# A change to a kernel

A Trainium2 kernel in raw Bass. Each change is traced through the code before it is run; then its result is given, and at the end why.

## The inputs

From the reference program:

~~~python
kernel_name = 'mk_decoder_preln_d4_seqx_r8_a0a6e4'
~~~

The reference program's inputs, by name, type and shape:

~~~text
x: float32 [16, 128, 128]
ctx_1024: float32 [16, 128, 128]
fside_SxS2_0: float32 [128, 128]
L0_attn_W_attn: float32 [128, 384]
L0_attn_W_proj: float32 [128, 128]
L0_xattn_ifgate_w: float32 [16, 384]
L0_xattn_ifgate_b: float32 [16]
L0_xattn_outnorm_w: float32 [128]
L0_ffn_w_gate: float32 [128, 8]
L0_ffn_w_noise: float32 [128, 8]
L0_ffn_Wd: float32 [8, 128, 64]
L0_ffn_bd: float32 [8, 64]
L0_ffn_Wu: float32 [8, 64, 128]
L0_ffn_bu: float32 [8, 128]
L1_attn_rotation_params: float32 [16, 8]
L1_attn_entangle_params: float32 [16, 8]
L1_xattn_ln_g: float32 [128]
L1_xattn_ln_b: float32 [128]
L1_xattn_cln_g: float32 [128]
L1_xattn_cln_b: float32 [128]
L1_xattn_Wq: float32 [128, 1024]
L1_xattn_Wkv: float32 [128, 128]
L1_xattn_Wo: float32 [1024, 128]
L1_xattn_Wff1: float32 [128, 1024]
L1_xattn_Wff2: float32 [512, 128]
L1_ffn_W1: float32 [512, 128]
L1_ffn_b1: float32 [512]
L1_ffn_W2: float32 [128, 512]
L1_ffn_b2: float32 [128]
L1_ffn_scale: float32 []
L2_attn_W_in: float32 [128, 512]
L2_attn_conv_w: float32 [256, 1, 4]
L2_attn_conv_b: float32 [256]
L2_attn_W_x: float32 [256, 96]
L2_attn_W_dt: float32 [64, 256]
L2_attn_b_dt: float32 [256]
L2_attn_A_log: float32 [256, 16]
L2_attn_D_param: float32 [256]
L2_attn_W_out: float32 [256, 128]
L2_xattn_W_q: float32 [128, 1024]
L2_xattn_W_k: float32 [128, 1024]
L2_xattn_W_v: float32 [128, 1024]
L2_xattn_W_out: float32 [1024, 128]
L2_xattn_b_out: float32 [128]
L2_ffn_w_gate: float32 [352, 128]
L2_ffn_w_up: float32 [352, 128]
L2_ffn_w_down: float32 [128, 352]
L3_attn_Wq: float32 [128, 512]
L3_attn_bq: float32 [512]
L3_attn_Wk: float32 [128, 512]
L3_attn_bk: float32 [512]
L3_attn_Wv: float32 [128, 512]
L3_attn_bv: float32 [512]
L3_attn_Wo: float32 [512, 128]
L3_attn_bo: float32 [128]
L3_attn_alpha: float32 [8, 64]
L3_attn_aug_param: float32 [1, 8, 64]
L3_attn_ln_scale: float32 [128]
L3_attn_ln_bias: float32 [128]
L3_xattn_w: float32 [1, 1, 128]
L3_xattn_u: float32 [1, 1, 128]
L3_ffn_gate_w: float32 [14, 128]
L3_ffn_w1: float32 [14, 128, 256]
L3_ffn_b1: float32 [14, 256]
L3_ffn_w2: float32 [14, 256, 128]
L3_ffn_b2: float32 [14, 128]
~~~

## The kernel

This version passes the check below. Parts that the changes do not touch are left out, as marked.

~~~python
from contextlib import ExitStack
import numpy as np
import concourse.bass as bass
from concourse import mybir
from concourse.alu_op_type import AluOpType as ALU
F32 = mybir.dt.float32
BF16 = mybir.dt.bfloat16
U32 = mybir.dt.uint32
I32 = mybir.dt.int32
ACT = mybir.ActivationFunctionType
AX = mybir.AxisListType
P = 128
NB = 16
D = 128
QUAD = 4
NQ = NB // QUAD
TOK = NB * P
QT = QUAD * P
FP4 = 16
FP4_LINKS = 8
# ... lines 21 to 34 stand in the diff
    "l2_ffn": dict(wg=(128, 384), wu=(128, 384), wd=(128, 352)),
    "l3_attn": dict(wq=(128, 512), wk=(128, 512), wv=(128, 512), bq=(128, 4), bk=(128, 4), bv=(128, 4),
                    wo=(128, 512), bo=(1, 128), alpha=(128, 4), aug=(128, 4), ln_scale=(128, 128),
                    ln_bias=(128, 128), heads=(128, 32)),
    "l3_rwkv": dict(w=(128, 1), u=(128, 1)),
    "l3_moe": dict(gate=(128, 14), w1=(128, 3584), b1=(128, 28), w2=(128, 3584), b2=(14, 128)),
}
EARLY = ("l0_attn", "l0_mlstm", "l0_moe", "l1_attn", "l1_xattn", "l1_ffn")
def spans(group):
    at, out = 0, {}
    for name, (rows, cols) in LAYOUT[group].items():
# ... lines 46 to 48 left out
def full(G, group, name):
    _, lo, hi = spans(group)[0][name]
    return G.pack[group][:, lo:hi]
def whole(x):
    return isinstance(x, int)
def after(eng, sem, value):
    if whole(value) and value <= 0:
        return
    eng.wait_ge(sem, value)
def heads4(ap):
    return ap.rearrange("p (h k) -> p h k", h=4)
def along(ap, shape):
    return ap.unsqueeze(len(ap.shape)).broadcast_to(shape)
def bodies(eng, body):
    body(0, 0)
    with eng.Fori(0, NB // 2 - 1) as i:
        body(i, 1)
        body(i, 2)
    body(0, NB - 1)
    body(0, NB)
class Scope:
    def __init__(self, nc, G, tag):
        self.nc, self.G, self.tag, self.stack, self.sems = nc, G, tag, ExitStack(), []
# ... lines 72 to 77 left out
    def sb(self, name, shape, dt=F32):
        return self.stack.enter_context(self.nc.sbuf_tensor(f"{self.tag}_{name}", shape, dt))
    def sem(self, name):
        handle = self.nc.alloc_semaphore(f"{self.tag}_{name}")
        self.sems.append(handle)
        return handle
    def block(self):
        return self.stack.enter_context(self.nc.Block())
def clear_spent(nc, G, sp, spent):
    numbers = sorted(handle.num for handle in spent)
    start = 0
    for n in range(1, len(numbers) + 1):
        if n == len(numbers) or numbers[n] != numbers[n - 1] + 1:
            sp.sem_clear(range(numbers[start], numbers[n - 1] + 1))
            start = n
    G.cleared += spent
class Link:
    def __init__(self, eng, sem, base=0):
        self.eng, self.sem, self.base, self.n = eng, sem, base, 0
    def __call__(self, ins):
        self.n += 1
        ins.then_inc(self.sem, 1)
        self.eng.wait_ge(self.sem, self.base + self.n)
    def note(self, ins):
        self.n += 1
        ins.then_inc(self.sem, 1)
    def catch(self):
        self.eng.wait_ge(self.sem, self.base + self.n)
def row_stats(nc, s, src, eps, twice=False):
    HALF = NB // 2
    st = s.sb("st", [P, NB, 2, 3])
    small = s.sb("small", [P, 4, NB])
# ... lines 110 to 114 left out
    own_pool = s.sem("rstd_own")
    own, ready, rstd, exponent = s.sem("stats_own"), s.sem("var_ready"), s.sem("rstd"), s.sem("exponent")
    def stats_of(dve, half):
# ... lines 118 to 122 left out
        both, apart, spread, apart2 = (small[:, n, bs] for n in range(4))
# ... lines 124 to 130 left out
        nc.vector.tensor_scalar(ve[:, bs], apart2, 1.0 / D, eps, ALU.mult, ALU.add).then_inc(ready, 1)
# ... lines 132 to 150 left out
def variances(nc, dve, own, done, G, bs, eps, twice):
    st, both, apart, spread = (G.st[:, bs], *(G.spread[:, n, bs] for n in range(3)))
    link = Link(dve, own)
    link.note(nc.vector.tensor_tensor(apart, st[:, :, 0, 1], st[:, :, 1, 1], ALU.subtract))
    link.note(nc.vector.tensor_tensor(both, st[:, :, 0, 1], st[:, :, 1, 1], ALU.add))
    link(nc.vector.tensor_tensor(spread, st[:, :, 0, 2], st[:, :, 1, 2], ALU.add))
    link.note(nc.vector.tensor_scalar(G.mean[:, bs], both, 0.5, None, ALU.mult))
    link(nc.vector.tensor_tensor(apart, apart, apart, ALU.mult))
    link(nc.vector.scalar_tensor_tensor(apart, apart, D / 4, spread, ALU.mult, ALU.add))
    if twice:
        link(nc.vector.tensor_scalar(G.var[:, bs], apart, 1.0 / D, None, ALU.mult))
    nc.vector.tensor_scalar(G.rs[:, bs], apart, 1.0 / D, eps, ALU.mult, ALU.add).then_inc(done, 1)
def scales(nc, pool, own, done, G, bs, eps, twice):
# ... lines 164 to 177 left out
class Ahead:
    def __init__(self, nc, G, s, first=NB - QUAD, twice=False, eps=1e-5):
        self.nc, self.G, self.first, self.twice, self.eps = nc, G, first, twice, eps
        self.seen, self.own, self.own_pool = s.sem("ahead_seen"), s.sem("ahead_own"), s.sem("ahead_own_pool")
        self.ready, self.scaled = s.sem("ahead_ready"), s.sem("ahead_scaled")
        self.applied = 0
        G.begun = self
    def stats(self, b):
        self.nc.vector.bn_stats(self.G.st[:, b, :, :].rearrange("p a c -> p (a c)"), self.G.x[:, b, :]).then_inc(self.seen, 1)
    def variances(self, dve):
        dve.wait_ge(self.seen, self.first)
        variances(self.nc, dve, self.own, self.ready, self.G, slice(0, self.first), self.eps, self.twice)
    def scales(self, pool):
        pool.wait_ge(self.ready, 1)
        scales(self.nc, pool, self.own_pool, self.scaled, self.G, slice(0, self.first), self.eps, self.twice)
    def apply(self, eng, ops, n):
        eng.wait_ge(self.scaled, 1)
        for b in range(self.applied, self.applied + n):
            normal(ops, self.G, b)
        self.applied += n
# ... lines 198 to 208 left out
        self.nc, self.G, self.first, self.applied, self.twice, self.eps = nc, G, begun.first, begun.applied, begun.twice, begun.eps
        self.own, self.own_pool, self.ready, self.scaled = (s.sem(n) for n in ("rest_own", "rest_own_pool", "rest_ready", "rest_scaled"))
        self.normed = s.sem("rest_normed0"), s.sem("rest_normed1")
        self.bs = slice(self.first, NB)
    def variances(self, dve):
        variances(self.nc, dve, self.own, self.ready, self.G, self.bs, self.eps, self.twice)
    def scales(self, pool):
        pool.wait_ge(self.ready, 1)
        scales(self.nc, pool, self.own_pool, self.scaled, self.G, self.bs, self.eps, self.twice)
# ... lines 218 to 231 left out
def layernorm(nc, G, tag, weights, src=None, outT=None, eps=1e-5, gT=None, bT=None, also=None, also_act=None,
              also_pool=None, fetch=None, more=(), twice=False):
# ... lines 234 to 236 left out
        src, begun, G.begun = (lambda b: G.x[:, b, :]), G.begun, None
    first, G.started = not G.started, True
    spent, G.spent = G.spent, []
    for handle in G.cleared:
        nc.release_semaphore(handle)
    G.cleared = []
# ... lines 243 to 248 left out
        block = s.block()
        @block.sync
        def _(sp):
            if fetch:
                for group in EARLY:
                    sp.wait_ge(G.loaded[group], 16)
                sp.dma_start(G.pack[fetch], G.aps[fetch]).then_inc(G.loaded[fetch], 16)
            clear_spent(nc, G, sp, spent)
            for group in (weights, *more) if weights else ():
                sp.wait_ge(G.loaded[group], 16)
# ... lines 259 to 283 left out
        def _(pool):
            if first:
                nc.gpsimd.memset(G.neg_half[:], -0.5)
            if begun is None:
                for half in range(2):
                    rstd_of(pool, half)
            else:
                rest.early(pool, nc.gpsimd, 1)
                rest.scales(pool)
                rest.late(pool, nc.gpsimd, 1)
            if also_pool:
                also_pool(pool)
        @block.tensor
        def _(pe):
            if first:
                pe.wait_ge(G.loaded["const"], 16)
            for q in range(NQ):
                if begun is None:
                    pe.wait_ge(normed, QUAD * (q + 1))
                else:
                    rest.wait_normed(pe, q)
                for j in range(QUAD):
                    mm = nc.tensor.transpose(G.ps[:, q, j * P:(j + 1) * P], G.xn[:, q * QUAD + j, :], G.c["ident"])
                mm.then_inc(turned, 1)
# ... lines 308 to 322 left out
        self.tag, self.kvT, self.w, self.proj, self.own_keys, self.b_out, self.bias = tag, kvT, w, proj, own_keys, b_out, bias
        self.ahead = ahead
# ... lines 325 to 327 left out
def wide_attention(nc, G, cfg):
    U, DV = 4, 64
# ... lines 330 to 336 left out
    with Scope(nc, G, cfg.tag) as s:
# ... lines 338 to 340 left out
        biased = s.sb("biased", [P, 2, 512]) if cfg.bias else None
# ... lines 342 to 352 left out
        ahead = Ahead(nc, G, s) if cfg.ahead else None
        T_BANK, O_BANK, RING = 4, 5, (6, 7)
        names = [name for name, *_ in cfg.proj]
        N_Q, N_K, N_V = 2, sum(n[0] == "k" for n in names), sum(n[0] in "v" or n == "kv" for n in names)
        block = s.block()
# ... lines 358 to 420 left out
                    mm = nc.tensor.transpose(G.ps[:, T_BANK, g * P:(g + 1) * P], probs[:, t % 4, g, :], G.c["ident"])
# ... lines 422 to 448 left out
                nc.tensor.matmul(G.ps[:, T_BANK, 0:P], G.c["ones_row"], cfg.b_out, start=True, stop=True).then_inc(b_made, 1)
# ... lines 450 to 574 left out
def narrow_attention(nc, G, tag, w=None, q_scale=None):
    H, DH, U, VP = 16, 8, 2, 32
# ... lines 577 to 583 left out
    with Scope(nc, G, tag) as s:
# ... lines 585 to 601 left out
        ahead = Ahead(nc, G, s, twice=not projected)
        DONE = OUT_LAG + U * ahead.first
        O_BANK, X_BANK = 6, 7
        Q, K, V, E = (slice(n * P, (n + 1) * P) for n in range(4))
        block = s.block()
# ... lines 607 to 643 left out
                    mm = nc.tensor.transpose(T_all[:, g * P:(g + 1) * P], probs[:, t % 4, g, :], G.c["ident"])
# ... lines 645 to 671 left out
                        mm = nc.tensor.transpose(G.ps[:, X_BANK, i * P:(i + 1) * P], oT[:, b % 2, i, :], G.c["ident"])
# ... lines 673 to 693 left out
            def take(b):
                act.wait_ge(p_made, b + 1)
                after(act, scored, U * (b - 1))
                after(act, k_ready, b - 1)
                nc.scalar.copy(k_sb[:, b % 2, :], G.ps[:, X_BANK, K])
                nc.scalar.activation(q_sb[:, b % 2, :], G.ps[:, X_BANK, Q], ACT.Copy, scale=SCALE).then_inc(q_set, 1)
                after(act, summed, U * (b - 3))
                nc.scalar.copy(v_sb[:, b % 4, :, 0:DH], by_head(G.ps[:, X_BANK, V], H)).then_inc(p_taken, 1)
# ... lines 702 to 746 left out
            def add(b):
                dve.wait_ge(out_made, b + 1)
                nc.vector.tensor_tensor(G.x[:, b, :], G.x[:, b, :], G.ps[:, X_BANK, E], ALU.add).then_inc(added, 1)
            def seen(b):
                dve.wait_ge(added, b + 1)
                ahead.stats(b)
                if b + 1 == ahead.first:
                    ahead.variances(dve)
# ... lines 755 to 785 left out
        def _(pool):
# ... lines 787 to 802 left out
            for t in range(STEPS + OUT_LAG + 1):
                b, s_ = at(t)
                if projected and 0 < t <= STEPS:
                    v = t - 1
                    pool.wait_ge(row_inverted, v + 1)
                    part = probs[:, v % 4, :, :]
# ... lines 809 to 818 left out
def l1_attn(nc, G):
    w = G.w["l1_attn"]
    with Scope(nc, G, "l1_attn_in") as s:
        q_scale = s.sb("q_scale", [P, 1])
        own = s.sem("own")
        def prepare(dve):
            nc.vector.scalar_tensor_tensor(q_scale[:], w["rot"], 8 ** -0.5, w["ent"], ALU.mult, ALU.mult).then_inc(own, 1)
        layernorm(nc, G, "l1_attn", "l1_attn", also=prepare)
        narrow_attention(nc, G, "l1_attn", q_scale=q_scale[:])
class Wkv:
    def __init__(self, nc, G, s):
        self.nc, self.G, self.w = nc, G, G.w["l3_rwkv"]
# ... lines 831 to 839 left out
        self.zeroed, self.exped, self.own, self.own_set, self.summed, self.den_set, self.num_set, self.inverted, self.used = (
            s.sem("wkv_" + n) for n in (
                "zeroed", "exped", "own", "own_set", "summed", "den_set", "num_set", "inverted", "used"))
    def exponentials(self, act):
        nc, G = self.nc, self.G
# ... lines 845 to 850 left out
        nc, G = self.nc, self.G
        for rows in (self.ek, self.ekv):
# ... lines 853 to 856 left out
    def prepare(self, pool):
        self.earlier_values(pool)
        self.decay(pool)
# ... lines 860 to 868 left out
    def scan(self, dve, q):
# ... lines 870 to 872 left out
        quad = slice(q * QUAD, (q + 1) * QUAD)
# ... lines 874 to 878 left out
        for out, n in ((self.num, 0), (self.den, 1)):
            ins = nc.vector.tensor_tensor(out[:], scans[n][:, :, 0:P], scans[n + 2][:, :, 2:2 + P], ALU.add)
        ins.then_inc(self.summed, 1)
    def add_own(self, pool, q):
        nc, quad = self.nc, slice(q * QUAD, (q + 1) * QUAD)
        pool.wait_ge(self.summed, q + 1)
        nc.gpsimd.tensor_tensor(self.den[:], self.den[:], self.cur[:, quad, :], ALU.add).then_inc(self.den_set, 1)
        pool.wait_ge(self.own_set, 1)
        nc.gpsimd.tensor_tensor(self.num[:], self.num[:], self.cur_v[:, quad, :], ALU.add).then_inc(self.num_set, 1)
# ... lines 888 to 895 left out
def l1_xattn(nc, G):
    w = G.w["l1_xattn"]
    with Scope(nc, G, "l1_xattn_in") as s:
        wkv = Wkv(nc, G, s)
        layernorm(nc, G, "l1_xattn", "l1_xattn", gT=w["ln_g"], bT=w["ln_b"], twice=True, also_act=wkv.exponentials,
                  also_pool=wkv.prepare)
# ... lines 902 to 905 left out
def swiglu(nc, G, w, wkv):
    CH = 4
    with Scope(nc, G, "swiglu") as s:
        gate = s.sb("gate", [P, 2, QT])
        hidden = s.sb("hidden", [P, CH, QT])
        made, gated, multiplied, out_made, added = (s.sem(n) for n in ("made", "gated", "multiplied", "out_made", "added"))
        ahead = Ahead(nc, G, s)
        block = s.block()
        @block.tensor
        def _(pe):
            def up(q, cs):
                for c in cs:
                    after(pe, multiplied, CH * q + c - 1)
                    for bank, chunk in ((2 * (c % 2), CH + c), (2 * (c % 2) + 1, c)):
                        mm = nc.tensor.matmul(G.ps[:, bank, :], w["wff1"][:, chunk * P:(chunk + 1) * P],
                                              G.xnT[:, bass.ds(q * QUAD, QUAD), :], start=True, stop=True)
                    mm.then_inc(made, 1)
            def down(q):
                pe.wait_ge(multiplied, CH * (q + 1))
                after(pe, added, q)
                for j in range(QUAD):
                    for c in range(CH):
                        mm = nc.tensor.matmul(G.ps[:, 4, j * P:(j + 1) * P], hidden[:, c, j * P:(j + 1) * P],
                                              w["wff2"][:, c * P:(c + 1) * P], start=c == 0, stop=c == CH - 1)
                mm.then_inc(out_made, 1)
# ... lines 931 to 938 left out
        def _(act):
            with act.Fori(0, NQ) as q:
                for c in range(CH):
                    act.wait_ge(made, CH * q + c + 1)
                    if c < 2:
                        act.wait_ge(multiplied, CH * q)
                    else:
                        act.wait_ge(multiplied, CH * q + c - 1)
                    nc.scalar.activation(gate[:, c % 2, :], G.ps[:, 2 * (c % 2), :], ACT.Silu).then_inc(gated, 1)
        @block.vector
        def _(dve):
            def body(q):
# ... lines 951 to 963 left out
                nc.vector.tensor_tensor(x, x, heads4(G.ps[:, 4, :]), ALU.add).then_inc(added, 1)
# ... lines 965 to 969 left out
                ahead.stats(b)
        @block.gpsimd
        def _(pool):
            wkv.own_values(pool)
            for q in range(NQ):
                wkv.add_own(pool, q)
                if q == NQ - 1:
                    ahead.scales(pool)
# ... lines 978 to 1103 stand in the diff
        bias = s.sb("bias", [P, 16, P])
        own = s.sem("own")
        def prepare(dve):
            for i in range(16):
                nc.vector.tensor_scalar(bias[:, i, :], w["bias"], 2.0 ** -(wide_head(i // 4, i % 4) + 1), None, ALU.mult)\
                  .then_inc(own, 1)
        layernorm(nc, G, "l2_xattn", "l2_xattn", also=prepare)
        wide_attention(nc, G, Wide(
            tag="l2_xattn", kvT=G.ctxT, own_keys=True,
# ... lines 1113 to 1137 left out
def l0_moe(nc, G):
    w = G.w["l0_moe"]
    E, CH = 8, 4
    layernorm(nc, G, "l0_moe", "l0_moe")
    with Scope(nc, G, "l0_moe") as s:
        logits = s.sb("logits", [P, NB, E])
        top8 = s.sb("top8", [P, NB, 8])
        work = s.sb("work", [P, 4, NB, E])
# ... lines 1146 to 1152 left out
        sel_e, bu = full(G, "const", "sel_e"), full(G, "l0_moe", "bu")
        (scored, own, padded, shifted, exped, gates_set, turned, gatesT_set, staged, made, relued, multiplied, out_made,
         added) = (s.sem(n) for n in ("scored", "own", "padded", "shifted", "exped", "gates_set", "turned", "gatesT_set",
                                      "staged", "made", "relued", "multiplied", "out_made", "added"))
        c_turned, c_stored = s.sem("c_turned"), s.sem("c_stored")
        C_BANK = (1, 2, 3, 1)
        ahead = Ahead(nc, G, s)
        block = s.block()
        @block.tensor
        def _(pe):
# ... lines 1163 to 1169 left out
                    mm = nc.tensor.transpose(G.ps[:, C_BANK[q], j * P:(j + 1) * P], G.wkv[:, q * QUAD + j, :], G.c["ident"])
# ... lines 1171 to 1173 left out
                mm = nc.tensor.transpose(G.ps[0:E, 4 + b // 4, (b % 4) * P:(b % 4 + 1) * P], gates[:, b, :], G.c["ident"])
            mm.then_inc(turned, 1)
            pe.wait_ge(gatesT_set, 1)
            with pe.Fori(0, NQ // 2) as i:
                for k in range(2):
# ... lines 1179 to 1191 left out
                    pe.wait_ge(staged, q + 1)
# ... lines 1193 to 1201 left out
        def _(act):
            def store_context(q):
                act.wait_ge(c_turned, q + 1)
                nc.scalar.activation(G.wkv[:, q * QUAD:(q + 1) * QUAD, :], heads4(G.ps[:, C_BANK[q], :]), ACT.Identity,
                                     bias=G.w["l1_xattn"]["cln_b"], scale=G.w["l1_xattn"]["cln_g"]).then_inc(c_stored, 1)
# ... lines 1207 to 1216 left out
            with act.Fori(0, NQ // 2) as i:
                for k in range(2):
                    q = 2 * i + k
                    for c in range(CH):
# ... lines 1221 to 1223 left out
                        nc.scalar.activation(hidden[:, c % 2, :], G.ps[:, 2 * (c % 2), :], ACT.Relu,
                                             bias=w["bd"][:, c:c + 1]).then_inc(relued, 1)
# ... lines 1226 to 1255 left out
        def _(pool):
            nc.gpsimd.memset(gatesT[:], 0.0).then_inc(padded, 1)
            nc.gpsimd.memset(gatesT_q[:], 0.0).then_inc(padded, 1)
            pool.wait_ge(gatesT_set, 1)
            with pool.Fori(0, NQ // 2) as i:
                for k in range(2):
                    q = 2 * i + k
                    pool.wait_ge(out_made, 2 * i)
                    nc.gpsimd.tensor_copy(gatesT_q[0:E, k, :].rearrange("p (b t) -> p b t", b=QUAD),
                                          gatesT[0:E, bass.ds(q * QUAD, QUAD), :]).then_inc(staged, 1)
            ahead.scales(pool)
def l0_mlstm(nc, G):
    w = G.w["l0_mlstm"]
    H, DH, CAP, EPS = 8, 16, 15.0, 5e-5
# ... lines 1270 to 1277 left out
        zeros = s.sb("zeros", [P, P])
# ... lines 1279 to 1314 left out
            nc.vector.tensor_scalar(bias15[:], w["bias"], 1.0 / CAP, None, ALU.mult)
# ... lines 1316 to 1319 left out
                link.note(nc.vector.tensor_scalar(minus[:, n, :], G.c["ident"][0:R3, 0:R3], -1.0, None, ALU.mult))
# ... lines 1321 to 1323 left out
            nc.vector.tensor_copy(thrice[:], G.c["ident"].rearrange("p (q k) -> p q k", q=NQ).unsqueeze(2)
                                  .broadcast_to([P, NQ, 3, 32]))
# ... lines 1326 to 1328 left out
        ahead = Ahead(nc, G, s, first=NB // 2)
        c_mean, c_rs, c_rstd, c_stats, c_scales = row_stats(nc, s, lambda b: context[:, b, :, :], 1e-5)
        E_BANK, S_BANK, O_BANK, R_BANK, G_BANK = (0, 1), (2, 3, 4, 5), 6, 7, (6, 7)
        block = s.block()
# ... lines 1333 to 1371 left out
            nc.tensor.transpose(G.ps[:, 6, 0:P], floor_row[:], G.c["ident"]).then_inc(cols_turned, 1)
# ... lines 1373 to 1406 left out
                    mm = nc.tensor.transpose(G.ps[:, R_BANK, at:at + P], o_sb[:, b % 2, g, :], G.c["ident"])
# ... lines 1408 to 1571 left out
def l2_mamba(nc, G):
    w = G.w["l2_mamba"]
    NS, TAPS = 16, 4
    M = 2 * NS
# ... lines 1576 to 1617 left out
        ahead = Ahead(nc, G, s)
        block = s.block()
# ... lines 1620 to 1686 left out
                nc.tensor.matmul(G.ps[:, SUM_BANK[half], :], G.c["ident"], hc[:, t % 4, half, :], start=False,
                                 stop=n == NS - 1).then_inc((sum0, sum1)[half], 1)
# ... lines 1689 to 1903 left out
            def add(q):
                dve.wait_ge(out_made, 2 * (q + 1))
                x = G.x[:, q * QUAD:(q + 1) * QUAD, :]
                nc.vector.tensor_tensor(x, x, bank4(OUT_BANK), ALU.add).then_inc(added, 1)
            for half in range(2):
                nc.vector.tensor_scalar(skip[:, half, :], G.c["ident"], w["d_skip"][:, half:half + 1], None, ALU.mult)
# ... lines 1910 to 1927 left out
                link.note(nc.vector.tensor_scalar(minus[:, n, :], G.c["ident"][0:3 * M, 0:3 * M], -1.0, None, ALU.mult))
# ... lines 1929 to 2000 left out
    scale, inverse = (m[:, 0:n] for m in small)
    blocks = lambda a: a.rearrange("p (n k) -> p n k", k=FP4)
    link(v.tensor_reduce(scale, src, AX.X, ALU.max, apply_absolute_value=True))
# ... lines 2004 to 2011 left out
def l2_ffn(nc, G):
    w = G.w["l2_ffn"]
    I = 352
    CH = [(0, 128), (128, 128), (256, 96)]
# ... lines 2016 to 2020 left out
        work = [s.sb(f"work{n}", [P, QUAD * I]) for n in range(2)]
        small = [s.sb(f"small{n}", [P, QUAD * I // FP4]) for n in range(2)]
# ... lines 2023 to 2031 left out
        ahead = Ahead(nc, G, s)
        block = s.block()
        blocks = lambda a: a.rearrange("p (n k) -> p n k", k=FP4)
# ... lines 2035 to 2072 left out
        def _(pool):
            ahead.scales(pool)
            ahead.apply(pool, nc.gpsimd, ahead.first)
# ... lines 2076 to 2088 left out
                    mm = nc.tensor.transpose(G.ps[:, 0, j * P:(j + 1) * P], xq[:, j, :], G.c["ident"])
# ... lines 2090 to 2155 left out
def l3_attn(nc, G):
    w = G.w["l3_attn"]
    H, DH, CH = 8, 64, 4
# ... lines 2159 to 2170 left out
        sel_e = full(G, "const", "sel_e")
# ... lines 2172 to 2178 left out
        small = s.sb("small", [P, 6, QUAD])
        both, apart, spread, mean, ve, rs = (small[:, n, :] for n in range(6))
# ... lines 2181 to 2187 left out
        ahead = Ahead(nc, G, s)
        Q_BANK, K_BANK, S_BANK, T_BANK, V_BANK, P_BANK, O_BANK = (0, 1), (2, 3), 4, 5, (6, 4), (7, 5), 3
        block = s.block()
# ... lines 2191 to 2208 left out
                    mm = nc.tensor.matmul(G.ps[:, O_BANK, j * P:(j + 1) * P], G.c["ones_row"], w["bo"], start=False, stop=True)
# ... lines 2210 to 2386 left out
        def _(pool):
            nc.gpsimd.memset(neg_half[:], -0.5).then_inc(exponent, 1)
            pool.wait_ge(exponent, 1)
            with pool.Fori(0, NQ) as q:
                pool.wait_ge(var_ready, q + 1)
                nc.gpsimd.tensor_tensor(rs, ve, neg_half[:], ALU.pow).then_inc(rstd, 1)
            ahead.scales(pool)
# ... lines 2394 to 2407 left out
            def seen(q):
                dve.wait_ge(added, q + 1)
                for b in range(QUAD * q, QUAD * (q + 1)):
                    ahead.stats(b)
                if QUAD * (q + 1) == ahead.first:
                    ahead.variances(dve)
# ... lines 2414 to 2426 left out
        def _(pool):
            rest.scales(pool)
            for q in range(NQ):
                quad = slice(q * QUAD, (q + 1) * QUAD)
                pool.wait_ge(gated, q + 1)
                nc.gpsimd.tensor_tensor(G.x[:, quad, :], G.x[:, quad, :], r[:, quad, :], ALU.add).then_inc(added, 1)
            ahead.scales(pool)
        @block.tensor
        def _(pe):
            for q in range(NQ):
                for j in range(QUAD):
                    mm = nc.tensor.transpose(G.ps[:, q, j * P:(j + 1) * P], G.wkv[:, q * QUAD + j, :], G.c["ident"])
                mm.then_inc(turned, 1)
        @block.scalar
        def _(act):
            for b in range(NB):
                if b in (0, LATE):
                    act.wait_ge(shifted, 1 if b == 0 else 2)
                nc.scalar.activation(r[:, b, :], G.x[:, b, :], ACT.Sigmoid, bias=shift[:, b:b + 1], scale=G.rs[:, b:b + 1])\
                  .then_inc(r_set, 1)
def l3_moe(nc, G):
    w = G.w["l3_moe"]
    E, CH = 14, 2
    layernorm(nc, G, "l3_moe", "l3_moe")
    with Scope(nc, G, "l3_moe") as s:
# ... lines 2452 to 2513 left out
        def _(pool):
            pool.wait_ge(gatesT_set, 1)
            with pool.Fori(0, NQ) as q:
                pool.wait_ge(bias_made, q)
                nc.gpsimd.tensor_copy(gates_one[:], gatesT[:, bass.ds(q * QUAD, QUAD), :]).then_inc(gated_copied, 1)
        @block.scalar
        def _(act):
# ... lines 2521 to 2525 left out
            with act.Fori(0, NQ) as q:
                for e in range(E):
                    act.wait_ge(h_made, E * q + e + 1)
                    act.wait_ge(y_made, E * q + max(e - 1, 0))
                    for c in range(CH):
                        ins = nc.scalar.activation(hidden[:, e % 2, c, :], G.ps[:, 2 * (e % 2) + c, :], ACT.Gelu,
                                                   bias=w["b1"][:, e * CH + c:e * CH + c + 1])
                    ins.then_inc(gelued, 1)
        @block.vector
        def _(dve):
# ... lines 2536 to 2552 left out
            with dve.Fori(0, NQ) as q:
# ... lines 2554 to 2561 left out
                quad = bass.ds(q * QUAD, QUAD)
                dve.wait_ge(summed, QUAD * E * (q + 1))
                dve.wait_ge(bias_made, q + 1)
                nc.vector.tensor_tensor(G.xn[:, quad, :], G.xn[:, quad, :], heads4(G.ps[:, 6, :]), ALU.add).then_inc(biased, 1)
                dve.wait_ge(biased, q + 1)
# ... lines 2567 to 2569 left out
                nc.vector.tensor_tensor(G.x[:, quad, :], G.x[:, quad, :], G.xn[:, quad, :], ALU.add).then_inc(added, 1)
def load(nc, G, aps):
    @G.first.sync
    def _(sp):
        half = NB // 2
        for n in range(2):
            sp.dma_start(G.x[:, n * half:(n + 1) * half, :], aps["x"][:, n * half:(n + 1) * half, :])\
              .then_inc(G.loaded[f"x{n}"], 16)
        for group in LAYOUT:
            if group == "l3_moe":
                continue
            sp.dma_start(G.pack[group], aps[group]).then_inc(G.loaded[group], 16)
            if group == "l0_attn":
                sp.dma_start(G.ctxT[:], aps["ctxT"]).then_inc(G.loaded["ctxT"], 16)
                sp.dma_start(G.ctx1, aps["ctx1"]).then_inc(G.loaded["ctx1"], 16)
def small_constants(nc, G, dve):
    dve.wait_ge(G.loaded["const"], 16)
# ... lines 2587 to 2591 left out
def store(nc, G, out):
    with Scope(nc, G, "store") as s:
        stored = s.sem("stored")
        block = s.block()
        @block.sync
        def _(sp):
            sp.dma_start(out, G.x[:]).then_inc(stored, 16)
            sp.wait_ge(stored, 16)
# ... lines 2600 to 2604 left out
def program(nc, aps, out, sublayers=None):
    stack = ExitStack()
    with stack:
        G = State()
        def sb(name, shape, dt=F32):
            return stack.enter_context(nc.sbuf_tensor(name, shape, dt))
# ... lines 2611 to 2626 left out
        for name in ("x0", "x1", "ctxT", "ctx1", *LAYOUT):
            G.loaded[name] = stack.enter_context(nc.semaphore(f"loaded_{name}"))
# ... lines 2629 to 2648 left out
        store(nc, G, out)
def constants():
    t = np.arange(P)
    n_values = 256 - 16 + 1
    values = 1.0 - np.power(np.linspace(0.0, 1.0, n_values, dtype=np.float32), np.float32(1.0 / np.e))
    values = np.concatenate([np.ones(15, np.float32), values.astype(np.float32)])
    back = t[:, None] - t[None, :]
    decay = np.where(back >= 0, values[np.clip(back, 0, P - 1)], 0.0)
    later = np.where(back >= 0, 0.0, NEG)
# ... lines 2658 to 2667 stand in the diff
def by_feature(v, rows=P):
    return v.reshape(-1, rows).T
def heads_of_64(w):
    return w.reshape(-1, 2, 2, 4, 64).transpose(0, 1, 3, 2, 4).reshape(-1, 1024)
def rows_of_64(w):
    return by_rows(w.reshape(2, 2, 4, 64, -1).transpose(0, 2, 1, 3, 4).reshape(1024, -1))
def rows_in_quadrants(w):
    spread = np.zeros((4, 4, 32, w.shape[1]))
# ... lines 2676 to 2679 left out
def laid_out(a):
# ... lines 2681 to 2684 left out
    L["l0_mlstm"] = dict(wg=by_rows(gates.T), bias=np.tile(a["L0_xattn_ifgate_b"].reshape(2, 8), (1, NB)).T,
                         gain=np.broadcast_to(a["L0_xattn_outnorm_w"], (P, D)))
    L["l0_moe"] = dict(wg=a["L0_ffn_w_gate"], wd=a["L0_ffn_Wd"].transpose(1, 0, 2).reshape(D, 512),
                       bd=by_feature(a["L0_ffn_bd"]), wu=by_rows(a["L0_ffn_Wu"].reshape(512, D)), bu=a["L0_ffn_bu"])
    L["l1_attn"] = dict(rot=a["L1_attn_rotation_params"].reshape(D, 1), ent=a["L1_attn_entangle_params"].reshape(D, 1))
    wkv = a["L1_xattn_Wkv"]
    L["l1_xattn"] = dict(ln_g=by_feature(a["L1_xattn_ln_g"]), ln_b=by_feature(a["L1_xattn_ln_b"]),
                         cln_g=by_feature(a["L1_xattn_cln_g"]), cln_b=by_feature(a["L1_xattn_cln_b"]),
# ... lines 2693 to 2699 stand in the diff
                         w_dt=np.concatenate([np.zeros_like(a["L2_attn_W_dt"]), a["L2_attn_W_dt"]]),
                         b_dt=by_feature(a["L2_attn_b_dt"]), a_log=by_rows(a["L2_attn_A_log"]),
                         d_skip=by_feature(a["L2_attn_D_param"]), w_out=by_rows(a["L2_attn_W_out"]))
    L["l2_xattn"] = dict(wq=heads_of_64(a["L2_xattn_W_q"]), wk=heads_of_64(a["L2_xattn_W_k"]), wv=a["L2_xattn_W_v"],
                         wo=rows_of_64(a["L2_xattn_W_out"]), b_out=a["L2_xattn_b_out"][None, :], bias=a["fside_SxS2_0"])
    rows352 = lambda m: by_rows(np.concatenate([m, np.zeros((384 - 352, D), m.dtype)]))
    L["l2_ffn"] = dict(wg=rows352(a["L2_ffn_w_gate"]), wu=rows352(a["L2_ffn_w_up"]), wd=a["L2_ffn_w_down"])
    heads = np.zeros((P, 4, 8))
# ... lines 2708 to 2715 left out
    L["l3_moe"] = dict(gate=a["L3_ffn_gate_w"].T, w1=a["L3_ffn_w1"].transpose(1, 0, 2).reshape(D, -1),
                       b1=by_feature(a["L3_ffn_b1"]), w2=by_rows(a["L3_ffn_w2"].reshape(-1, D)), b2=a["L3_ffn_b2"])
# ... lines 2718 to 2744 left out
~~~

## The check

Each version is built for the chip and then run in the instruction-level simulator with its race detector on. The run must end, and the outputs must be finite and agree with the reference within bounds. A version can fail by a data race, a semaphore race, a deadlock, NaN or inf, wrong values, a read of memory that it has not written, or a refusal by the build. The simulator fills memory that was never written with NaN and refuses most reads of bytes that still belong to an earlier tile.

## Change 1, to the kernel above

~~~diff
--- before.py
+++ after.py
@@ -21,14 +21,14 @@
 NEG = -1.0e30
 LAYOUT = {
     "const": dict(ident=(128, 128), mask_qk=(128, 128), mask_kq=(128, 128), decay=(128, 128),
-                  heads=(128, 16), heads16=(128, 8), sel_e=(8, 512), pairs=(128, 8), rows3=(128, 32), pair16=(128, 2)),
+                  heads=(128, 16), heads16=(128, 8), sel_e=(8, 512), low=(128, 56), rows3=(128, 32), pair16=(128, 2)),
     "l0_attn": dict(wq=(128, 128), wk=(128, 128), wv=(128, 128), wo=(128, 512)),
     "l0_mlstm": dict(wg=(128, 48), bias=(128, 2), gain=(128, 128)),
     "l0_moe": dict(wg=(128, 8), wd=(128, 512), bd=(128, 4), wu=(128, 512), bu=(8, 128)),
     "l1_attn": dict(rot=(128, 1), ent=(128, 1)),
     "l1_xattn": dict(ln_g=(128, 1), ln_b=(128, 1), cln_g=(128, 1), cln_b=(128, 1), wq=(128, 1024), wkk=(128, 128),
                      wv=(128, 64), wo=(128, 1024), wff1=(128, 1024), wff2=(128, 512)),
-    "l1_ffn": dict(w1=(128, 512), b1=(128, 4), w2=(128, 512), b2=(1, 128), scale=(128, 1)),
+    "l1_ffn": dict(w1=(128, 512), b1=(128, 4), w2=(128, 512), b2=(128, 128), scale=(128, 1)),
     "l2_mamba": dict(w_in=(128, 512), conv_w=(128, 8), conv_b=(128, 2), w_x=(128, 256), w_bc=(128, 192), w_dt=(128, 256),
                      b_dt=(128, 2), a_log=(128, 32), d_skip=(128, 2), w_out=(128, 256)),
     "l2_xattn": dict(wq=(128, 1024), wk=(128, 1024), wv=(128, 1024), wo=(128, 1024), b_out=(1, 128), bias=(128, 128)),
@@ -978,126 +978,155 @@
                 wkv.divide(pool, q)
 def l1_ffn(nc, G):
     w = G.w["l1_ffn"]
-    K = 32
-    layernorm(nc, G, "l1_ffn", "l1_ffn")
+    CH = ROWS = 4
+    DIAG, FOURS, OWN, QUARTER = (G.c["low"][:, lo:hi] for lo, hi in ((0, 4), (4, 8), (8, 24), (24, 56)))
     with Scope(nc, G, "l1_ffn") as s:
-        moved = s.sb("moved", [K, NB, D])
-        odd = s.sb("odd", [P, 2, D])
-        even1 = s.sb("even1", [P, 2, 512])
-        even2 = s.sb("even2", [P, 2, 512])
-        w1 = s.sb("w1", [P, 2, 512])
-        w2 = s.sb("w2", [P, 2, 512])
-        hT = s.sb("hT", [P, 2, 512])
-        zeroed, padded, shifted, staged, low1, low2, w1_set, w2_set, h_made, gelued, out_made, added = (
-            s.sem(n) for n in ("zeroed", "padded", "shifted", "staged", "low1", "low2", "w1_set", "w2_set", "h_made", "gelued",
-                               "out_made", "added"))
+        odd_at = s.sb("odd_at", [P, NB, ROWS, 32])
+        even_at = s.sb("even_at", [P, NB, 32])
+        near = s.sb("near", [P, QUAD, P])
+        even = s.sb("even", [P, P])
+        even_rows = s.sb("even_rows", [P, 2, QUAD, P])
+        z = s.sb("z", [P, P])
+        hT = s.sb("hT", [P, 2, CH, QT])
+        cleared, placed, biased, prepared, near_set, even_set, rows_set, h_made, gelued, z_made, z_set, out_made, added = (
+            s.sem(n) for n in ("cleared", "placed", "biased", "prepared", "near_set", "even_set", "rows_set", "h_made", "gelued",
+                               "z_made", "z_set", "out_made", "added"))
         n_blocks = spans("l2_ffn")[1] // FP4
-        work = [s.sb(f"work{n}", [P, n_blocks * FP4]) for n in range(2)]
-        small = [s.sb(f"small{n}", [P, n_blocks]) for n in range(2)]
+        part = n_blocks // 2
+        work = [s.sb(f"work{n}", [P, part * FP4]) for n in range(2)]
+        small = [s.sb(f"small{n}", [P, part]) for n in range(2)]
         fp4_own, w_rounded = s.sem("fp4_own"), s.sem("w_rounded")
+        def clear(pool):
+            nc.gpsimd.memset(odd_at[:], 0.0).then_inc(cleared, 1)
+            nc.gpsimd.memset(even_at[:], 0.0).then_inc(cleared, 1)
+        layernorm(nc, G, "l1_ffn", "l1_ffn", also_pool=clear)
         ahead = Ahead(nc, G, s)
+        OUT = 4, 7
+        near_ps, (even_ps, rows_ps, z_ps) = G.ps[:, 5, :], (G.ps[:, 6, n * P:(n + 1) * P] for n in range(3))
         block = s.block()
-        @block.sync
-        def _(sp):
-            sp.dma_start(moved[1:K, :, :], G.xn[0:K - 1, :, :]).then_inc(shifted, 16)
         @block.gpsimd
         def _(pool):
-            nc.gpsimd.memset(moved[0:1, :, :], 0.0).then_inc(zeroed, 1)
-            pool.wait_ge(zeroed, 1)
-            pool.wait_ge(shifted, 16)
-            pool.wait_ge(padded, 3)
-            def body(i, k):
-                b, slot = 2 * i + k, k % 2
-                if whole(b) and b >= NB:
-                    return
-                after(pool, low2, b - 1)
-                nc.gpsimd.tensor_copy(odd[0:K, slot, :], G.xn[0:K, b, :])
-                nc.gpsimd.tensor_tensor(even1[0:K, slot, :].rearrange("p (i a) -> p i a", i=4),
-                                        moved[:, b, :].unsqueeze(1).broadcast_to([K, 4, D]),
-                                        along(G.c["pairs"][0:K, 0:4], [K, 4, D]), ALU.mult)
-                nc.gpsimd.tensor_tensor(
-                    even2[0:K, slot, :].rearrange("k (r i p) -> k r i p", r=4, i=4),
-                    moved[:, b, :].rearrange("k (p r) -> k r p", r=4).unsqueeze(2).broadcast_to([K, 4, 4, 32]),
-                    along(G.c["pairs"][0:K, 4:8], [K, 4, 32]).unsqueeze(1).broadcast_to([K, 4, 4, 32]),
-                    ALU.mult).then_inc(staged, 1)
-            for b in range(NB):
-                body(0, b)
-                if b == NB - 2:
-                    ahead.scales(pool)
+            pool.wait_ge(cleared, 2)
+            for q in range(NQ):
+                quad = slice(q * QUAD, (q + 1) * QUAD)
+                nc.gpsimd.tensor_tensor(even_at[:, quad, 0:16].rearrange("p b (i r) -> p b i r", r=ROWS),
+                                        along(G.xnT[:, quad, 9:16:2], [P, QUAD, 4, ROWS]),
+                                        FOURS.unsqueeze(1).unsqueeze(1).broadcast_to([P, QUAD, 4, ROWS]), ALU.mult).then_inc(placed, 1)
+                for r in range(ROWS):
+                    ins = nc.gpsimd.tensor_copy(odd_at[:, quad, r, r:r + 13:4], G.xnT[:, quad, 10:17:2])
+                ins.then_inc(placed, 1)
+                x = G.x[:, quad, :]
+                nc.gpsimd.tensor_tensor(x, x, w["b2"].unsqueeze(1).broadcast_to([P, QUAD, P]), ALU.add).then_inc(biased, 1)
+            ahead.scales(pool)
+            ahead.apply(pool, nc.gpsimd, 4)
         @block.tensor
         def _(pe):
-            def body(i, k):
-                b, slot = 2 * i + k, k % 2
-                now, before = not whole(b) or b < NB, not whole(b) or b > 0
-                if now:
-                    pe.wait_ge(staged, b + 1)
-                    after(pe, w1_set, b)
-                    nc.tensor.matmul(G.ps[:, 0, :], odd[:, slot, :], even1[:, slot, :], start=True, stop=True)\
-                      .then_inc(low1, 1)
-                    after(pe, w2_set, b)
-                    nc.tensor.matmul(G.ps[:, 1, :], odd[:, slot, :], even2[:, slot, :], start=True, stop=True)\
-                      .then_inc(low2, 1)
-                if before:
-                    pe.wait_ge(gelued, b)
-                    after(pe, added, b - 1)
-                    for c in range(4):
-                        nc.tensor.matmul(G.ps[:, 4, 0:P], hT[:, 1 - slot, c * P:(c + 1) * P],
-                                         w2[:, 1 - slot, c * P:(c + 1) * P], start=c == 0, stop=False)
-                    nc.tensor.matmul(G.ps[:, 4, 0:P], G.c["ones_row"], w["b2"], start=False, stop=True).then_inc(out_made, 1)
-                if now:
-                    pe.wait_ge(w1_set, b + 1)
-                    after(pe, gelued, b - 1)
-                    for c in range(4):
-                        mm = nc.tensor.matmul(G.ps[:, 2 + slot, c * P:(c + 1) * P], w1[:, slot, c * P:(c + 1) * P],
-                                              G.xnT[:, b, :], start=True, stop=True)
-                    mm.then_inc(h_made, 1)
-            bodies(pe, body)
+            def prepare(q):
+                pe.wait_ge(placed, 2 * q + 1)
+                after(pe, near_set, q)
+                after(pe, even_set, q)
+                after(pe, rows_set, q)
+                quad = slice(q * QUAD, (q + 1) * QUAD)
+                for c in range(CH):
+                    nc.tensor.matmul(near_ps[32 * c:32 * c + QUAD, :], G.xnT[:, quad, 2 + 2 * c], G.xnT[:, quad, :], start=True, stop=True)
+                for c in range(CH):
+                    nc.tensor.matmul(even_ps[32 * c:32 * c + QUAD, :], G.xnT[:, quad, 1 + 2 * c], G.c["ident"], start=True, stop=True)
+                for j in range(QUAD):
+                    mm = nc.tensor.matmul(rows_ps[32 * j:32 * j + 32, :], even_at[:, q * QUAD + j, :],
+                                          QUARTER.unsqueeze(1).broadcast_to([P, 4, 32]), start=True, stop=True)
+                mm.then_inc(prepared, 1)
+            def up(q):
+                for c in range(CH):
+                    after(pe, gelued, CH * (q - 1) + c + 1)
+                    nc.tensor.matmul(G.ps[:, c, :], w["w1"][:, c * P:(c + 1) * P], G.xnT[:, q * QUAD:(q + 1) * QUAD, :],
+                                     start=True, stop=False, skip_group_check=True)
+                pe.wait_ge(near_set, q + 1)
+                pe.wait_ge(even_set, q + 1)
+                for c in range(CH):
+                    rows = slice(32 * c, 32 * c + QUAD)
+                    mm = nc.tensor.matmul(G.ps[:, c, :], even[rows, :], near[rows, :, :], start=False, stop=True, skip_group_check=True)
+                mm.then_inc(h_made, 1)
+            def down(q):
+                out = G.ps[:, OUT[q % 2], :]
+                pe.wait_ge(placed, 2 * q + 2)
+                after(pe, z_set, q)
+                for r in range(ROWS):
+                    pe.wait_ge(gelued, CH * q + r + 1)
+                    for j in range(QUAD):
+                        rows = slice(32 * j, 32 * j + 32)
+                        mm = nc.tensor.matmul(z_ps[rows, :], odd_at[:, QUAD * q + j, r, :], hT[:, q % 2, r, j * P:(j + 1) * P],
+                                              start=r == 0, stop=r == ROWS - 1, skip_group_check=True)
+                mm.then_inc(z_made, 1)
+                after(pe, added, q - 1)
+                for j in range(QUAD):
+                    for c in range(CH):
+                        nc.tensor.matmul(out[:, j * P:(j + 1) * P], hT[:, q % 2, c, j * P:(j + 1) * P], w["w2"][:, c * P:(c + 1) * P],
+                                         start=c == 0, stop=False, skip_group_check=True)
+                pe.wait_ge(z_set, q + 1)
+                pe.wait_ge(rows_set, q + 1)
+                mm = nc.tensor.matmul(out, z[:], even_rows[:, q % 2, :, :], start=False, stop=True, skip_group_check=True)
+                mm.then_inc(out_made, 1)
+            prepare(0)
+            up(0)
+            prepare(1)
+            for q in range(NQ):
+                if q + 1 < NQ:
+                    up(q + 1)
+                down(q)
+                if q + 2 < NQ:
+                    prepare(q + 2)
         @block.vector
         def _(dve):
-            def body(i, k):
-                b, slot = 2 * i + k, k % 2
-                now, before = not whole(b) or b < NB, not whole(b) or b > 0
-                if now:
-                    dve.wait_ge(low1, b + 1)
-                    after(dve, h_made, b - 1)
-                    nc.vector.scalar_tensor_tensor(w1[:, slot, :], G.ps[:, 0, :], w["scale"], w["w1"], ALU.mult,
-                                                   ALU.add).then_inc(w1_set, 1)
-                    dve.wait_ge(low2, b + 1)
-                    after(dve, out_made, b - 1)
-                    nc.vector.scalar_tensor_tensor(w2[:, slot, :], G.ps[:, 1, :], w["scale"], w["w2"], ALU.mult,
-                                                   ALU.add).then_inc(w2_set, 1)
-                if before:
-                    if b == NB:
-                        ahead.apply(dve, nc.vector, QUAD)
-                    dve.wait_ge(out_made, b)
-                    nc.vector.tensor_tensor(G.x[:, b - 1, :], G.x[:, b - 1, :], G.ps[:, 4, 0:P], ALU.add)\
-                      .then_inc(added, 1)
-                    dve.wait_ge(added, b)
-                    ahead.stats(b - 1)
-                    if b == ahead.first:
-                        ahead.variances(dve)
-                    if b in (NB - 2, NB - 1):
-                        ahead.apply(dve, nc.vector, QUAD)
-            for rows in (odd, even1, even2):
-                nc.vector.memset(rows[:], 0.0).then_inc(padded, 1)
-            dve.wait_ge(G.loaded["l2_ffn"], 16)
             blocks = G.pack["l2_ffn"].rearrange("p (n k) -> p n k", k=FP4)
-            fp4(nc, Link(dve, fp4_own), blocks, blocks, work, small, w_rounded)
-            for b in range(NB + 1):
-                body(0, b)
+            def take(q):
+                dve.wait_ge(prepared, q + 1)
+                after(dve, h_made, q)
+                nc.vector.tensor_tensor(near[:], heads4(near_ps), along(DIAG, [P, QUAD, P]), ALU.mult).then_inc(near_set, 1)
+                nc.vector.tensor_scalar(even[:], even_ps, w["scale"], None, ALU.mult).then_inc(even_set, 1)
+                after(dve, out_made, q - 1)
+                nc.vector.tensor_tensor(even_rows[:, q % 2, :, :].rearrange("p j (i m) -> p j i m", i=4),
+                                        rows_ps.rearrange("p (i m) -> p i m", i=4).unsqueeze(1).broadcast_to([P, QUAD, 4, 32]),
+                                        along(OWN.rearrange("p (j i) -> p j i", j=QUAD), [P, QUAD, 4, 32]), ALU.mult).then_inc(rows_set, 1)
+            def take_z(q):
+                dve.wait_ge(z_made, q + 1)
+                after(dve, out_made, q)
+                nc.vector.tensor_scalar(z[:], z_ps, w["scale"], None, ALU.mult).then_inc(z_set, 1)
+            def add(q):
+                dve.wait_ge(out_made, q + 1)
+                dve.wait_ge(biased, q + 1)
+                x = G.x[:, q * QUAD:(q + 1) * QUAD, :]
+                nc.vector.tensor_tensor(x, x, heads4(G.ps[:, OUT[q % 2], :]), ALU.add).then_inc(added, 1)
+            def seen(q):
+                dve.wait_ge(added, q + 1)
+                for b in range(QUAD * q, QUAD * (q + 1)):
+                    ahead.stats(b)
+                if QUAD * (q + 1) == ahead.first:
+                    ahead.variances(dve)
+            take(0)
+            take(1)
+            for q in range(NQ):
+                take_z(q)
+                if q > 0:
+                    seen(q - 1)
+                if q < 2:
+                    if q == 0:
+                        dve.wait_ge(G.loaded["l2_ffn"], 16)
+                    some = blocks[:, q * part:(q + 1) * part, :]
+                    fp4(nc, Link(dve, fp4_own, FP4_LINKS * q), some, some, work, small, w_rounded)
+                    dve.wait_ge(w_rounded, q + 1)
+                if q == NQ - 1:
+                    ahead.apply(dve, nc.vector, 5)
+                add(q)
+                if q + 2 < NQ:
+                    take(q + 2)
+            seen(NQ - 1)
         @block.scalar
         def _(act):
-            def body(i, k):
-                b, slot = 2 * i + k, k % 2
-                if whole(b) and b >= NB:
-                    return
-                act.wait_ge(h_made, b + 1)
-                after(act, out_made, b - 1)
-                for c in range(4):
-                    ins = nc.scalar.activation(hT[:, slot, c * P:(c + 1) * P], G.ps[:, 2 + slot, c * P:(c + 1) * P],
-                                               ACT.Gelu, bias=w["b1"][:, c:c + 1])
-                ins.then_inc(gelued, 1)
-            bodies(act, body)
+            for q in range(NQ):
+                act.wait_ge(h_made, q + 1)
+                after(act, out_made, q - 1)
+                for c in range(CH):
+                    nc.scalar.activation(hT[:, q % 2, c, :], G.ps[:, c, :], ACT.Gelu, bias=w["b1"][:, c:c + 1]).then_inc(gelued, 1)
 def l2_xattn(nc, G):
     w = G.w["l2_xattn"]
     with Scope(nc, G, "l2_xattn_in") as s:
@@ -2658,10 +2687,13 @@
     heads = np.repeat(np.eye(16), 8, axis=0)
     heads16 = np.repeat(np.eye(8), 16, axis=0) / 4.0
     sel_e = np.repeat(np.eye(8), 64, axis=1)
-    pairs = np.zeros((P, 8))
-    pairs[2 + 2 * np.arange(8), np.arange(8)] = 1.0
+    row = t % 32
+    diag = row[:, None] == np.arange(4)
+    fours = t[:, None] % 4 == np.arange(4)
+    own = (t[:, None] // 32 * 4 + row[:, None] // 4 == np.arange(16)) & (row[:, None] < 16)
+    quarter = t[:, None] // 4 == np.arange(32)
     return dict(ident=np.eye(P), mask_qk=later, mask_kq=later.T, decay=decay.T, heads=heads, heads16=heads16, sel_e=sel_e,
-                pairs=pairs, rows3=np.tile(np.eye(32), (4, 1)) * (np.arange(P)[:, None] < 96), pair16=np.tile(np.repeat(np.eye(2), 16, axis=0), (4, 1)) / 4.0)
+                low=np.concatenate([diag, fours, own, quarter], axis=1), rows3=np.tile(np.eye(32), (4, 1)) * (np.arange(P)[:, None] < 96), pair16=np.tile(np.repeat(np.eye(2), 16, axis=0), (4, 1)) / 4.0)
 def by_rows(w, rows=P):
     n = w.shape[0] // rows
     return w.reshape(n, rows, -1).transpose(1, 0, 2).reshape(rows, -1)
@@ -2693,7 +2725,7 @@
                          wq=heads_of_64(a["L1_xattn_Wq"]), wkk=np.tile(wkv[:, :64], (1, 2)), wv=wkv[:, 64:],
                          wo=rows_of_64(a["L1_xattn_Wo"]), wff1=a["L1_xattn_Wff1"], wff2=by_rows(a["L1_xattn_Wff2"]))
     L["l1_ffn"] = dict(w1=a["L1_ffn_W1"].T, b1=by_feature(a["L1_ffn_b1"]), w2=by_rows(a["L1_ffn_W2"].T),
-                       b2=a["L1_ffn_b2"][None, :], scale=np.broadcast_to(a["L1_ffn_scale"], (P, 1)))
+                       b2=np.broadcast_to(a["L1_ffn_b2"], (P, D)), scale=np.broadcast_to(a["L1_ffn_scale"], (P, 1)))
     L["l2_mamba"] = dict(w_in=a["L2_attn_W_in"], conv_w=by_rows(a["L2_attn_conv_w"].reshape(2 * P, 4)),
                          conv_b=by_feature(a["L2_attn_conv_b"]), w_x=by_rows(bc_first(a["L2_attn_W_x"])),
                          w_bc=by_rows(np.tile(a["L2_attn_W_x"][:, 64:], (1, 3))),
~~~

### Trace

1. The diff by hunk.
 - LAYOUT: `pairs` (8 columns) becomes `low` (56 columns), and `b2` becomes (128, 128).
 - l1_ffn buffers: `odd_at`, `even_at`, `near`, `even`, `even_rows`, `z`, `hT`, and half-size `work`/`small`. There are 13 new semaphores. Layernorm moves inside the scope with `also_pool=clear`.
 - Pool: fills `even_at` and `odd_at`, and adds `b2` to `G.x`.
 - PE: `prepare`, `up`, `down` on banks 0-3 (h), 5 (near), 6 (even, rows, z in columns 0:384), and 4/7 (out).
 - DVE: `take`, `take_z`, `add`, `seen`, fp4 in two parts. ACT: Gelu per chunk.
 - Constants: `low` is built from diag, fours, own and quarter. `b2` is broadcast to P rows.

2. Constants. The widths 4+4+16+32 give 56, matching `low=(128, 56)` and the slices (0,4), (4,8), (8,24), (24,56). `b2` is (128,128) on both sides. Closed.

3. Algebra of the first product. The old term for chunk c was xn[2+2c,d]·xn[1+2c,a]. The new near row 32c+j is token 2+2c of block j dotted with all 512 tokens, and DIAG keeps row j's own block. `even` row 32c+j is token 1+2c, scaled. The K=4 matmul over `even[rows, :]`, `near[rows, :, :]` adds that term into bank c. For c=3 the rows are 96:100, with a legal start partition. Rows 4..31 of each quadrant are read by DVE from banks 5 and 6, but the matmuls take only rows 0..3. Do those rows hold written PSUM bytes? Earlier sublayers use banks 5 and 6, with deciding writes left out, so nothing is concluded from them.

4. Algebra of the second. `odd_at[:, quad, r, r:r+13:4]` covers r, r+4, r+8, r+12, four places for tokens 10,12,14,16. z row 32j+4i+r is token 10+2i dotted with hidden chunk r. `even_at` puts token 9+2i, masked by d%4==r, at 4i+r. QUARTER collects d//4==p, giving xn[9+2i, 4p+r]. OWN at index 4j+i keeps row 32j+4i+r. This matches the old `(p r) -> r p` layout.

5. Never-written bytes. `clear` memsets both placement buffers and Pool waits `cleared` 2 before filling. `z_ps` gets M=32 in each of four quadrants, so all 128 rows exist before `take_z`. `even_rows` is written whole. The clear runs in the layernorm's block, before the new block reads it.

6. Written bits in banks 0-3. In `up`, each bank c receives one `start=True` matmul over all 512 columns, then one `start=False` over the same 512. No other start falls between them in that bank, so both terms add.

7. Written bits in bank 6. In `down`, r=0 starts for j=0..3, each on its own quadrant 32j. The Trainium skill's PSUM page says a start clears the bank only on the quadrants written, so r=1..3 accumulate properly. Even and rows groups are single matmuls and need no bits later. Closed.

8. Written bits in the out bank. The lines are:
 `for j in range(QUAD): for c in range(CH): ... start=c == 0, stop=False`
 and then `matmul(out, z[:], even_rows[...], start=False, stop=True)`.
 Take q=0, bank 4, all 128 partitions:
 - j=0, c=0 clears the bank's bits and sets columns 0:128. c=1..3 accumulate there.
 - j=1, c=0 starts again. Does it clear only 128:256? The same PSUM page says the start clears the whole 2 KiB bank on every quadrant touched, data kept. Bits of 0:128 go to clear, and 128:256 get set.
 - j=2, then j=3, do the same. After j=3, c=3 only columns 384:512 have bits set.
 - The last matmul covers 0:512 with `start=False`. Where the bit is clear it overwrites: columns 0:384 become only the low-rank z term. Columns 384:512 accumulate properly.
 So h·w2 is lost for blocks 0, 1 and 2 of the quad. For q=1 in bank 7, q=2 in bank 4 and q=3 in bank 7 the same occurs. `skip_group_check=True` silences a group check here. The old code kept each group within one start until its close, so it was unaffected.

9. Can anything order this away? PE matmuls run in program order and the flags are fixed, so the loss occurs on every schedule. `add(q)` then adds the damaged bank to `G.x`: 12 of 16 token blocks miss the main FFN output, leaving finite wrong numbers.

10. Bank 6 sharing. DVE in `take(1)` reads `rows_ps` after `even_set` 2. PE in `up(1)` waits `even_set` 2, then runs four N=512 matmuls, and `down(0)` writes `z_ps` in bank 6 after `placed` 2 and `gelued` 1. Is the rows read ordered before it? `rows_set` 2 is not waited until `prepare(2)`. The columns differ (128:256 against 256:384), but bank and quadrants are the same, so a PSUM collision is possible. In time, the DVE read of 512 elements is about 0.7 µs and four 512-column matmuls precede the z write, so overlap is unlikely though unordered.

11. Deadlock walk. PE: prepare(0), up(0), prepare(1), up(1), down(0). DVE: take(0), take(1) with `out_made` 0, take_z(0) for `z_made` 1. down(0) gets `z_set` 1 and `rows_set` 1, so `out_made` 1. add(0), then take(2) needs `prepared` 3, `h_made` 2, `out_made` 1, all available. Last: up(3) needs take(3) after add(1), and down(3) needs take_z(3). Before that, `seen(2)` gives 12 blocks, the variances and Pool's scales, so `apply` proceeds. Counts close.

12. fp4: 1120/16 = 70 blocks, part 35, work 560 floats each. The second Link base is `FP4_LINKS` times 1, after `w_rounded` 1. hT slot q%2 is rewritten after `out_made` q-1, which covers down(q-2). Pool's `biased` precedes each `add(q)` by wait.

13. Weighing: the repeated start in bank 4/7 is certain on every schedule and removes most of the FFN output. The unordered bank 6 pair is a lesser, possible conflict that could be flagged first. The forecast is wrong values.

Verdict before the run: it gives wrong values (chance of passing: 4 in 100).

### Result

The version failed with a data race.

~~~text
PsumBankConflict: PSUM bank conflict (core 0): PE WRITE(ps) and the earlier DVE READ(ps) both use PSUM bank 6, partitions 0-31, and nothing orders them: the earlier instruction is DVE instruction #1077 and engine PE is only synchronized with DVE instructions through #1076.
Prior Instruction I-9755 : DVE TensorTensor out=[dt.float32@l1_ffn_even_rows_set+512:[[1024, 128], [1, 512]]] in=[dt.float32@ps_set+3200:[[4096, 128], [0, 4], [1, 128]], dt.float32@w_const_set+1056:[[1138, 128], [1, 16], [0, 32]]] op=AluOpType.mult  update:S[l1_ffn_rows_set]++1
Current Instruction I-9522 :  PE Matmult wait:S[l1_ffn_gelued]>=1 out=[dt.float32@ps_set+3328:[[4096, 32], [1, 128]]] in=[dt.float32@l1_ffn_hT_set:[[4096, 128], [1, 128]], dt.float32@l1_ffn_odd_at_set:[[2048, 128], [1, 32]]] start_tensor_calc=True stop_tensor_calc=False tile_size=(128, 32) tile_position=(0, 0) 
~~~

## Trying a fix

Step 10 found it: in I-9522, `down(0)` writes bank 6 behind `l1_ffn_gelued` 1, while DVE #1077, I-9755 of `take(1)`, reads it; PE knows only #1076. `down(q)` must first await `rows_set` for `take(q+1)`. Step 8 holds as well; only the out bank's first matmul may start.

~~~diff
--- before.py
+++ after.py
@@ -1051,4 +1051,5 @@
                 pe.wait_ge(placed, 2 * q + 2)
                 after(pe, z_set, q)
+                pe.wait_ge(rows_set, min(q + 2, NQ))
                 for r in range(ROWS):
                     pe.wait_ge(gelued, CH * q + r + 1)
@@ -1062,5 +1063,5 @@
                     for c in range(CH):
                         nc.tensor.matmul(out[:, j * P:(j + 1) * P], hT[:, q % 2, c, j * P:(j + 1) * P], w["w2"][:, c * P:(c + 1) * P],
-                                         start=c == 0, stop=False, skip_group_check=True)
+                                         start=j == 0 and c == 0, stop=False, skip_group_check=True)
                 pe.wait_ge(z_set, q + 1)
                 pe.wait_ge(rows_set, q + 1)
~~~

The wait orders every DVE read of bank 6 in `take(q+1)` before the z writes. It cannot close a cycle: `take(q+1)` needs `out_made` only up to q, and `min` stops at the four increments. With one start, the other columns have clear bits, so their c=0 matmul overwrites and the z term adds everywhere. The risks are a fault in left-out code and unwritten rows 4..31 read by DVE; both look smaller than the two cured faults. Chance of passing: 83 in 100.

The patched version passed the check.

The run confirms that the wait and the start flag together satisfy the check; neither hunk was tested alone, and the patched version was not run on a chip. The wait cures the race in `down(0)` to `down(2)`. It gives up the overlap of the z matmuls with the `rows_ps` read of `take(q+1)`. In `down(3)` it adds nothing, and the later `pe.wait_ge(rows_set, q + 1)` is now redundant. No further place in the printed lines of `l1_ffn` shows the same slip.

## Why change 1 failed

Two engines on one PSUM bank and quadrant must be ordered whatever the columns; the Trainium skill's PSUM page gives the rule. It says that the chip neither arbitrates nor stalls: an overlap raises `PSUM_COLLISION` and can corrupt the read. A run on a chip can go wrong if the two meet in time. Before the change, each low-rank product had its own bank, rewritten only after `w1_set` or `w2_set`; each output group had one start.

The trace in hindsight. Step 10 found the reported pair, then discounted it: "so overlap is unlikely though unordered". The race detector asks for an ordering, not for an estimate of time. Step 13 then ranked the pair as "a lesser, possible conflict" below the flag fault, although the missing order is present on every schedule. The output matmuls of `down(0)` come later in PE order than the reported write, and wrong values are judged only on a run that ends.

Step 10 also named only the `take(1)` case. By the same count, `down(1)` against `take(2)` and `down(2)` against `take(3)` were unordered, and the patched version orders these too.

Two smaller slips did not affect the verdict. Step 11 puts `seen(2)` before `take_z(3)`, while the code runs `take_z(3)` first and `seen(2)` after it, still before `ahead.apply`. Of the 13 semaphores that step 1 calls new, `h_made`, `gelued`, `out_made` and `added` were there before, so 9 names are new.

Step 8 holds by the PSUM page's whole-bank clear. No run shows its values, because the failing version stopped at the race and the patched version carries both hunks. There `start=j == 0 and c == 0` clears once, and later blocks overwrite where their bits are clear.

To carry over. When a change puts several results in one PSUM bank, check that each PE write is ordered, directly or through other waits, after the last earlier access by another engine to that bank and quadrant, and not only after the access just before that one. The same holds for each access by another engine after a PE write. Rank an unordered pair by the missing wait, not by estimated time.
